# A change to a kernel

A Trainium2 kernel in raw Bass. Each change is traced through the code before it is run; then its result is given, and at the end why.

## The inputs

From the reference program:

~~~python
kernel_name = 'mk_conv_preact_d2_conv_nchw128_r4_fb5ca2'
~~~

The reference program's inputs, by name, type and shape:

~~~text
x: float32 [2, 32, 64, 64]
L0_conv_offset_w: float32 [8, 32, 3, 3]
L0_conv_offset_b: float32 [8]
L0_conv_weight_w: float32 [4, 32, 3, 3]
L0_conv_weight_b: float32 [4]
L0_conv_proj_w: float32 [32, 32, 1, 1]
L0_conv_bn_gamma: float32 [32]
L0_conv_bn_beta: float32 [32]
L1_conv_w_p: float32 [18, 32, 3, 3]
L1_conv_b_p: float32 [18]
L1_conv_w_m: float32 [9, 32, 3, 3]
L1_conv_b_m: float32 [9]
L1_conv_w_conv: float32 [32, 32, 3, 3]
~~~

## The kernel

This version passes the check below. Parts that the changes do not touch are left out, as marked.

~~~python
from contextlib import ExitStack
from itertools import zip_longest
import concourse.bass as bass
from concourse import mybir
ALU = mybir.AluOpType
ACT = mybir.ActivationFunctionType
F32 = mybir.dt.float32
I32 = mybir.dt.int32
U32 = mybir.dt.uint32
AX_X = mybir.AxisListType.X
P = 128
B, C, H, W = 2, 32, 64, 64
HW = H * W
CORNERS = P // C
WP = W + 2
FLAT = (H + 2) * WP
TT = 4
GPIX = TT * P
GROWS = GPIX // W
GB = HW // GPIX
NG = B * GB
XPARTS = 2
PT = 34
TAB = P * PT
# ... lines 25 to 29 left out
REACH = 2
SIDE = 2 * REACH + 1
WIN = SIDE * SIDE
MARGIN = P
GT = 4
DT = 9 - GT
PAIRS = 10
SPREADS = 3
CONV1 = 3 * 32 + 27
REACH1 = 5
WROWS = 2 * REACH1 + 2
XROWS = H - 1 + WROWS
XTOP = REACH1 - 1
GN_EPS = 1e-5
# ... lines 44 to 64 stand in the diff
        def psum(name, shape):
            return ctx.enter_context(nc.psum_tensor(name, shape, F32))
        def sem(name):
            return ctx.enter_context(nc.semaphore(name))
        table = [[nc.dram_tensor(f"table{l}{b}", [TAB, P], F32, kind="Internal").ap() for b in range(B)]
                 for l in range(2)]
        positions = [nc.dram_tensor(f"positions{b}", [MARGIN + TAB + MARGIN, C], F32, kind="Internal").ap()
                     for b in range(B)]
# ... lines 73 to 93 stand in the diff
        aff = sb("aff", [P, 3, 2])
        trow = sb("trow", [P, PT, P])
        coord = sb("coord", [P, 2, TT * 3 * 9])
# ... lines 97 to 105 left out
        wsoft = sb("wsoft", [P, 3, UT])
        wshift = sb("wshift", [P, 2, 2, UT * 4])
# ... lines 108 to 114 stand in the diff
        far_flag = sb("far_flag", [1, 1], I32)
        off1 = sb("off1", [P, NG])
        off1_top = sb("off1_top", [P, 1])
        off1_flag = sb("off1_flag", [1, 1], I32)
        rhat = sb("rhat", [P, 2, TT * DT, WROWS])
        rdist = sb("rdist", [P, TT * DT, WROWS])
        got_all = sb("got", [P, TT, GT * P])
# ... lines 122 to 127 left out
        wwgt = v_flat[:, 1120:1120 + 2 * UT * WIN].rearrange("p (k t n) -> p k t n", k=2, t=UT)
        rel = v_flat[:, 1520:1520 + 2 * UT * 4]
        wown = v_flat[:, 1584:1584 + UT * 4]
        prow = [sb("prow", [P, PT, C])[:],
                v_flat[:, 1616:1616 + PT * C].rearrange("p (t c) -> p t c", c=C)]
        prod = sb("prod", [P, 2, GT * P])
        anew_got = y0[:].rearrange("p g n -> p (g n)")[:, 0:TT * 9 * P].rearrange("p (t n) -> p t n", t=TT)
# ... lines 135 to 145 stand in the diff
        xcol = [y0[:, b * GB:(b + 1) * GB, :].rearrange("p a n -> p (a n)")[:, 0:XROWS * C] for b in range(B)]
        fin = ysumT[:, :, 0:P]
        fin_anew = ysumT[0:C, 0, :]
        zero = sb("zero", [P, C])
        ps_pair = psum("ps_pair", [P, 2 * GPIX])
        ps_tab = [ps_pair[:, k * GPIX:(k + 1) * GPIX] for k in range(2)]
        ps_raw = psum("ps_raw", [P, GPIX])
# ... lines 153 to 161 left out
        early_in = sem("early_in")
        later_in = sem("later_in")
# ... lines 164 to 166 left out
        slot_taken = sem("slot_taken")
# ... lines 168 to 180 left out
        logit = sem("logit")
        gate = sem("gate")
# ... lines 183 to 189 stand in the diff
        ysumT_copied = [sem(f"ysumT_copied{k}") for k in range(2)]
        y_mm = [sem(f"y_mm{k}") for k in range(2)]
# ... lines 192 to 217 left out
        again = {k: sem(f"again_{k}") for k in (
            "ready", "tab_mm", "tab_copied", "tab_out", "conv_raw", "conv_sb", "conv_mm", "conv_read", "logit",
            "gate", "index", "used", "turned", "ysumT_copied", "y_mm", "y_copied", "step", "taken", "turning")}
        again_arrived = [sem(f"again_arrived{t}") for t in range(TT)]
        anew = {k: sem(f"anew_{k}") for k in (
            "ready", "conv_raw", "conv_sb", "conv_mm", "conv_read", "logit", "gate", "index", "used", "trans",
# ... lines 224 to 235 stand in the diff
            done = sum(len(c) for c in CONVS.values())
            CONVS[kind, i] = [(done + k, bg) for k, bg in enumerate([(0, i)] if kind == "G" else UNITS[i])]
        CONV_OF = {n: (item, bg) for item, convs in CONVS.items() for n, bg in convs}
        def windows_in(m):
            return [n for n in range(NW) if n * STEPS // NW == m]
        def finished_in(m):
            done = [(1, n // TT) for n in windows_in(m) if n % TT == TT - 1]
# ... lines 243 to 248 left out
        GATHER_OPS = ((0, 1, 2, 3, 4), (5, 6, 7, 8, 9), (10, 11, 12, 13), (14,))
        def small_in(m):
            i, t = m // TT + 2, m % TT
            gather = [("G", i, k) for k in GATHER_OPS[t]] if i < NGA else []
            window = []
            for v, at in WEIGHT_STEPS.items():
                if m in at:
                    j, n = at.index(m), len(at)
                    window = [("W", v, k) for k in range(15 * j // n, 15 * (j + 1) // n)]
# ... lines 258 to 276 left out
        def shifted_view(b, g, r0, r1):
            dy, dx = g // 2, g % 2
            v = xn[C * g:C * (g + 1), b, :].rearrange("p (r c) -> p r c", c=WP)
            return v[:, 1 - dy + r0:1 - dy + r1, 1 - dx:1 - dx + W]
        def raw_view(b, g, r0, r1):
            return raw[C * g:C * (g + 1), b, :].rearrange("p (r c) -> p r c", c=W)[:, r0:r1, :]
        def table_view(tab, chunk):
            return tab.rearrange("(p t) w -> p t w", p=P)[:, chunk.start:chunk.stop, :]
# ... lines 285 to 291 stand in the diff
                for e in ("act", "pool", "dve")}
        NT = len(CHUNKS) + 2 * len(PCHUNKS)
        POOL_ADDS = {0: (2, 4, 6), 1: (2, 4)}
        ROWS_IN = {1: [0], 2: [1, 2], 3: [3, 4], 4: [5, 6], 5: [7, 8]}
# ... lines 296 to 298 left out
        def _(sp):
            for b in range(B):
                for h in range(XPARTS):
                    a, z = h * HW // XPARTS, (h + 1) * HW // XPARTS
# ... lines 303 to 310 stand in the diff
                    sp.dma_start(table_view(tab, chunk), rows_of[:, chunk.start:chunk.stop, :]).then_inc(done, 16)
            def load_columns(b):
                sp.wait_ge(tab_out[f"1{b}"], 16 * len(CHUNKS))
                sp.wait_ge(xcol_clear, b + 1)
                for h in range(2):
                    src = bass.AP(table[1][b].tensor, (WP + 1) * P, [[P, W], [WP * P, H], [1, C]])
                    dst = xcol[b][W * h:W * (h + 1), (XTOP + 1) * C:(XTOP + 1 + H) * C]
                    sp.dma_start(dst.rearrange("p (r c) -> p r c", c=C), src).then_inc(xcol_in[b], 16)
            send(table[0][0], trow, CHUNKS, 0, tab_copied, tab_out["00"])
            sp.wait_ge(pads_zero, 3)
            for b in range(B):
                for r in (0, MARGIN + TAB):
                    sp.dma_start(positions[b][r:r + MARGIN, :], zero[:]).then_inc(margin_out, 16)
            for b in range(B):
# ... lines 325 to 343 stand in the diff
            load_columns(0)
            def store(b, i, u):
                sp.wait_ge(out_copied, b * GB + i + 1)
                for t in range(TT):
                    sp.dma_start(out[b].rearrange("c h w -> c (h w)")[:, bass.ds(i * GPIX + t * P, P)],
                                 fin[C * t:C * (t + 1), u, :]).then_inc(stored[u], 16)
            for g, rows in ROWS_IN.items():
# ... lines 351 to 359 left out
            for u in range(2):
                sp.wait_ge(stored[u], 16 * TT * NG // 2)
            with sp.If(is_off(sp)):
                for b in range(B):
                    with sp.Fori(0, GB) as i:
                        sp.wait_ge(anew["out_copied"], b * GB + i + 1)
                        sp.dma_start(out[b].rearrange("c h w -> c (h w)")[:, bass.ds(i * GPIX, GPIX)],
                                     fin_anew).then_inc(anew["stored"], 16)
                sp.wait_ge(anew["stored"], 16 * NG)
        @block.gpsimd
        def _(pool):
            def normalise(l, b):
                pool.wait_ge(affine, AFFINE[l, b])
                for g, r0, r1 in SHARES[l, b]["pool"]:
                    nc.gpsimd.tensor_scalar(shifted_view(b, g, r0, r1), raw_view(b, g, r0, r1),
                                            aff[C * g:C * (g + 1), b, 0:1], aff[C * g:C * (g + 1), b, 1:2],
                                            ALU.mult, ALU.add).then_inc(norm_pool, 1)
                pool.wait_ge(norm_pool, NORM["pool"][l, b])
            def gather(tab, S, slot, t, done, into=got):
                for s in range(S):
                    k = t * S + s
                    pool.indirect_dma_start(into[t][:, s * P:(s + 1) * P], None, tab,
                                            bass.IndirectOffsetOnAxis(ap=idx[:, slot, k:k + 1], axis=0),
                                            ).then_inc(done, 16)
            nc.gpsimd.memset(xn[:, 0, :], 0.0).then_inc(pads_zero, 1)
            nc.gpsimd.memset(xn[:, 1, :], 0.0).then_inc(pads_zero, 1)
# ... lines 386 to 399 stand in the diff
                    with pool.Fori(0, n) as i:
                        pool.wait_ge(again["index"], (i if b == 0 else i + (GB - NGA)) + 1)
                        pool.sem_inc(again["taken"], 1)
                        for t in range(TT):
                            gather(table[0][b], 4, 0, t, again_arrived[t])
# ... lines 405 to 414 left out
            for b in range(B):
                pool.wait_ge(tab_out[f"1{b}"], 16 * len(CHUNKS))
                with pool.Fori(0, GB // 2) as i:
                    for u in range(2):
                        g = b * GB + 2 * i + u
                        pool.wait_ge(index, NGA + g + 1)
                        for t in range(TT):
                            pool.wait_ge(used, (NGA + g) * TT + t + 1)
                            pool.sem_inc(slot_taken, 1)
                            gather(table[1][b], GT, u, t, arrived[1][t])
            with pool.If(is_off(pool)):
                for b in range(B):
                    with pool.Fori(0, GB) as i:
                        pool.wait_ge(anew["index"], b * GB + i + 1)
                        pool.sem_inc(anew["taken"], 1)
                        for t in range(TT):
                            gather(table[1][b], 9, 0, t, anew_arrived[t],
# ... lines 432 to 439 stand in the diff
            def normalise(l, b, part=slice(None)):
                act.wait_ge(pads_zero, 3)
                act.wait_ge(affine, AFFINE[l, b])
                for g, r0, r1 in SHARES[l, b]["act"][part]:
                    nc.scalar.activation(shifted_view(b, g, r0, r1), raw_view(b, g, r0, r1), ACT.Identity,
                                         bias=aff[C * g:C * (g + 1), b, 1:2],
                                         scale=aff[C * g:C * (g + 1), b, 0:1]).then_inc(norm_act, 1)
# ... lines 447 to 454 left out
            def copy_conv(l, n, k, made, copied, n_turned=None, n_spread=None, N=None):
# ... lines 456 to 461 left out
                nc.scalar.activation(conv_out[k][0:N, :], ps_raw[0:N, :], ACT.Identity,
                                     bias=bias[l][0:N, 0:1]).then_inc(copied, 1)
            def exps(slot, n, made, done):
                act.wait_ge(made, n + 1)
                nc.scalar.activation(mod[:, slot, 0:TT * 4], shifted[:, slot, :], ACT.Exp).then_inc(done, 1)
# ... lines 467 to 469 left out
            def copy_y(k, g, folded, n_folded, done):
                act.wait_ge(folded, n_folded)
                nc.scalar.activation(y0[:, bass.ds(g, 1), :].rearrange("p a n -> p (a n)"),
                                     (ps_x[2] if k == 0 else ps_o)[:, :], ACT.Copy).then_inc(done, 1)
            def copy_conv0(n):
                copy_conv(0, n, n % 2, conv_raw, conv_sb, AT[CONV_OF[n - 2][0]] + 1 if n >= 2 else None)
            def exps0(item):
                kind, i = item
                if kind == "G":
                    exps(i % 2, AT[item], logit, gate)
                else:
                    act.wait_ge(logit, AT[item] + 1)
                    nc.scalar.activation(wshift[:, i % 2, 1, :], wshift[:, i % 2, 0, :], ACT.Exp).then_inc(gate, 1)
            def copy_sums0(k, i):
                if i >= 1:
                    act.wait_ge(y_mm[k], i)
                copy_sums(k, win_summed if k else turned, TT * (i + 1), (window_bank if k else gather_bank)[i % 2],
# ... lines 487 to 495 stand in the diff
            copy_rows(trow, P, CHUNKS[5:], 5, tab_mm, tab_copied)
            exps0(ITEMS[0])
# ... lines 498 to 511 stand in the diff
                        copy_y0(*kj)
                for item in logits_in(m):
                    exps0(item)
                for kj in finished_in(m):
                    copy_sums0(*kj)
                for n in CONV_AT.get(m, []):
# ... lines 518 to 520 left out
            with act.If(is_far(act)):
                act.wait_ge(again["ready"], 1)
                copy_rows(trow, P, CHUNKS, 0, again["tab_mm"], again["tab_copied"])
                for b, a in ((0, NGA), (1, 0)):
                    with act.Fori(a, GB) as i:
                        n = i - NGA if b == 0 else i + (GB - NGA)
                        copy_conv(0, n, 0, again["conv_raw"], again["conv_sb"], N=12)
                        exps(0, n, again["logit"], again["gate"])
                        copy_sums(0, again["turned"], TT * (n + 1), ps_x[0], again["ysumT_copied"])
# ... lines 530 to 536 stand in the diff
                                         scale=aff[:, 2, 0:1]).then_inc(gelu, 1)
            def sigmoids(g, u):
                act.wait_ge(logit, NI + g + 1)
                nc.scalar.activation(mod[:, u, :].rearrange("p (t s) -> p t s", s=9),
                                     coord[:, u, :].rearrange("p (t n) -> p t n", n=27)[:, :, 18:27],
                                     ACT.Sigmoid).then_inc(gate, 1)
# ... lines 543 to 561 left out
            def column_weights(g, u, k):
                act.wait_ge(spread_mm, SPREADS * g + k + 1)
                nc.scalar.activation(chat[u][:, k, :], ps_raw[:, :], ACT.Abs).then_inc(chat_abs, 1)
                act.wait_ge(chat_abs, SPREADS * g + k + 1)
# ... lines 566 to 578 left out
            def group(g, u, more=3, free=None):
                first = isinstance(g, int) and g == 0
                rows = ROWS_IN.get(g, []) if isinstance(g, int) else []
# ... lines 582 to 620 left out
            with act.If(is_off(act)):
                act.wait_ge(anew["ready"], 1)
                act.wait_ge(stored[0], 16 * TT * NG // 2)
                for b in range(B):
                    with act.Fori(b * GB, (b + 1) * GB) as g:
                        copy_conv(1, g, 0, anew["conv_raw"], anew["conv_sb"], N=27)
                        act.wait_ge(anew["logit"], g + 1)
                        nc.scalar.activation(mod[:, 0, :].rearrange("p (t s) -> p t s", s=9),
                                             coord[:, 0, :].rearrange("p (t n) -> p t n", n=27)[:, :, 18:27],
                                             ACT.Sigmoid).then_inc(anew["gate"], 1)
# ... lines 631 to 639 left out
        def _(pe):
# ... lines 641 to 643 left out
            def make_rows(l, b, width, chunks, n0, copied, made, banks=ps_tab):
                for c, chunk in enumerate(chunks):
# ... lines 646 to 648 left out
                    for k, t in enumerate(chunk):
                        dst = banks[n % len(banks)][:, k * width:(k + 1) * width]
                        src = xn[0:width, b, t:t + PT * (P - 1) + 1:PT]
# ... lines 652 to 662 left out
            def convolve_apart(l, b, r, made):
                v = xn[:, b, :].rearrange("p (r c) -> p r c", c=WP)
                for k in range(4):
                    ty, tx = 2 * (k // 2), 2 * (k % 2)
                    m, at = min(32, CONV1 - 32 * k), 32 * k
# ... lines 668 to 681 left out
            def start_conv(l, n, b, g, spreads=0):
                if n >= 1:
                    pe.wait_ge(conv_sb, n)
                if spreads:
                    pe.wait_ge(chat_abs, SPREADS * spreads)
# ... lines 687 to 691 left out
            def turn_item(item):
                m = AT[item]
                if m:
                    pe.wait_ge(conv_read, m)
                for j, (n, _) in enumerate(CONVS[item]):
                    pe.wait_ge(conv_sb, n + 1)
                    for t in range(TT):
                        last = nc.tensor.matmul(ps_conv[0][:, j * TT + t, :], conv_out[n % 2][0:CONV1, t * P:(t + 1) * P],
                                                foldc[0:CONV1, 0:12], start=True, stop=True)
                last.then_inc(conv_mm, 1)
# ... lines 702 to 708 left out
            def sum_windows(n):
# ... lines 710 to 712 left out
                pe.wait_ge(win_used, n + 1)
# ... lines 714 to 718 left out
            def fold_y(k, i):
                pe.wait_ge(ysumT_copied[k], i + 1)
                if i >= 1:
                    pe.wait_ge(y_copied[k], i)
                nc.tensor.matmul((ps_x[2] if k == 0 else ps_o)[:, :], fold[:], ysumT[:, k, :], start=True,
# ... lines 724 to 730 stand in the diff
            turn_item(ITEMS[0])
            make_rows(0, 0, P, CHUNKS[2:], 2, tab_copied, tab_mm)
            start_conv0(1)
# ... lines 734 to 752 stand in the diff
                if t == 0 and i >= 2:
# ... lines 754 to 761 stand in the diff
                    pe.wait_ge(far_in, 1)
                    pe.wait_ge(conv_sb, NG)
# ... lines 764 to 770 stand in the diff
                for b, a in ((0, NGA), (1, 0)):
                    with pe.Fori(a, GB) as i:
                        n = i - NGA if b == 0 else i + (GB - NGA)
                        pe.wait_ge(again["ready"], n + 1)
                        convolve(0, b, i * GROWS, again["conv_raw"])
                        pe.wait_ge(again["conv_sb"], n + 1)
                        pe.sem_inc(again["turning"], 1)
                        turn_conv(0, 0, again["conv_mm"])
                        for t in range(TT):
                            pe.wait_ge(again["used"], n * TT + t + 1)
# ... lines 781 to 784 left out
            def spread_columns(g, k):
                if SPREADS * g + k:
                    pe.wait_ge(chat_abs, SPREADS * g + k)
# ... lines 788 to 791 left out
            def interpolate(tile, pair):
                g, t = tile // TT, tile % TT
                b, n = g // GB, pair_number(g, t, pair)
                if t == 0 and pair == 0:
                    pe.wait_ge(chat_in, SPREADS * (g + 1))
# ... lines 797 to 800 left out
                for h in range(2):
                    at, tap = (t + h, 8) if pair == 2 else (t, GT + 2 * pair + h)
# ... lines 803 to 807 left out
            def turn_samples(tile):
# ... lines 809 to 820 left out
                pe.wait_ge(used, NGA * TT + tile + TT + 1)
# ... lines 822 to 826 left out
            def convolve_samples(g, bank, steps_of, tiles):
                pe.wait_ge(trans_copied, 2 * (TT * g + tiles.stop))
                b = g // GB
                for s in steps_of:
                    for t in tiles:
# ... lines 832 to 838 left out
                        else:
                            at = (g % GB) * GPIX
# ... lines 841 to 861 left out
            for g in range(NG):
# ... lines 863 to 868 left out
                rows = ROWS_IN.get(g, [])
                for t in range(TT):
# ... lines 871 to 880 left out
                    if t == 0 and g + 1 < NG:
                        if g + 2 < NG:
                            pe.wait_ge(conv_sb, NG + g + 3)
                        if rows:
                            pe.wait_ge(tab_copied, NT + len(CHUNKS) + rows[0] + 1)
# ... lines 886 to 890 left out
                    elif t == 2:
                        fill(4, 7)
                        if rows[1:]:
                            pe.wait_ge(chat_abs, SPREADS * (g + 2))
# ... lines 895 to 900 left out
                    elif t == 2 and conv:
                        if rows[1:]:
                            pe.wait_ge(tab_copied, NT + len(CHUNKS) + rows[1] + 1)
# ... lines 904 to 908 left out
                    if g == NG - 2 and t == 2:
                        pe.wait_ge(off_in, 1)
                        pe.wait_ge(chat_abs, SPREADS * NG)
                        nc.tensor.transpose(ps_raw[0:1, 0:P], off1_top[:, 0:1], idn[:]).then_inc(off_turned, 1)
# ... lines 913 to 920 left out
            with pe.If(is_off(pe)):
                for b in range(B):
                    with pe.Fori(b * GB, (b + 1) * GB) as g:
# ... lines 924 to 926 left out
                        pe.sem_inc(anew["taken"], 1)
                        turn_conv(1, 0, anew["conv_mm"])
                        for t in range(TT):
                            pe.wait_ge(anew["used"], g * TT + t + 1)
# ... lines 931 to 946 left out
        def _(dve):
            at = {"step": 0}
# ... lines 949 to 956 left out
            def loop(start, end, steps_each, body):
                first = at["step"]
# ... lines 959 to 964 left out
            def finish_affine(n, col):
# ... lines 966 to 970 left out
                if col == 2:
                    nc.vector.tensor_tensor(aff[:, 2, 1:2], bet[:], aff[:, 2, 1:2], ALU.subtract).then_inc(affine, 1)
                else:
                    nc.vector.tensor_scalar(aff[:, col, 1:2], aff[:, col, 1:2], -1.0, None,
                                            ALU.mult).then_inc(affine, 1)
# ... lines 976 to 980 left out
            def normalise(l, b):
                dve.wait_ge(affine, AFFINE[l, b])
                dve.wait_ge(pads_zero, 3)
                for g, r0, r1 in SHARES[l, b]["dve"]:
                    nc.vector.tensor_scalar(shifted_view(b, g, r0, r1), raw_view(b, g, r0, r1),
                                            aff[C * g:C * (g + 1), b, 0:1], aff[C * g:C * (g + 1), b, 1:2],
                                            ALU.mult, ALU.add).then_inc(norm_dve, 1)
            usual = dict(conv_mm=conv_mm, conv_read=conv_read, logit=logit, gate=gate, index=index)
            def coordinates(l, g, slot, n, on, taps=None):
                D = S_OF[l]
                S = taps or (4, GT)[l]
# ... lines 992 to 1018 left out
            def indices(l, slot, n, on, taps=None):
# ... lines 1020 to 1026 left out
                nc.vector.tensor_tensor(idx[:, slot, 0:N], rowidx[:, 0:N], fl[:, N:2 * N],
                                        ALU.add).then_inc(on["index"], 1)
            def softmax(slot, n, on):
                dve.wait_ge(on["gate"], n + 1)
# ... lines 1031 to 1035 left out
            def corner_weights(l, slot, n, on, taps=None):
                S = taps or (4, GT)[l]
# ... lines 1038 to 1045 left out
                else:
                    dve.wait_ge(on["gate"], n + 1)
# ... lines 1048 to 1071 left out
            def next_places(g, u, k, made):
# ... lines 1073 to 1124 left out
                elif k == 11:
                    dve.wait_ge(index, NGA + g)
# ... lines 1127 to 1132 left out
                elif k == 13:
                    dve.wait_ge(gate, n + 1)
# ... lines 1135 to 1145 left out
                elif k == 15:
                    dve.wait_ge(chain[0], made["row"])
                    nc.vector.tensor_tensor(idx[:, u, 0:N], rowidx[:, 0:N], fl[:, N:2 * N],
                                            ALU.add).then_inc(index, 1)
                elif k == 16:
                    dve.wait_ge(used, (NGA + g) * TT)
# ... lines 1152 to 1156 left out
            def weigh_rows(g, t, u, first, between=lambda k: None):
                tile = g * TT + t
                for pair in pairs_of(t):
# ... lines 1160 to 1166 left out
                    if pair < 2:
                        dst = vprod[:, t % 2].rearrange("p w (d c) -> p d w c", c=C)[:, 2 * pair:2 * pair + 2]
                        hats_of = rhat[:, u, t * DT + 2 * pair:t * DT + 2 * pair + 2, :]
                    else:
                        dst, hats_of = vlast[:], rhat[:, u, t * DT + 4:(t + 1) * DT + 5:DT, :]
                    nc.vector.tensor_tensor(
# ... lines 1173 to 1175 left out
                        hats_of.unsqueeze(3).broadcast_to([P, 2, WROWS, C]), ALU.mult).then_inc(v_read, 1)
# ... lines 1177 to 1179 left out
                nc.vector.tensor_tensor(vprod[:, t % 2, 0:half, :], vprod[:, t % 2, 0:half, :],
                                        vprod[:, t % 2, half:WROWS, :], ALU.add).then_inc(v_added, 1)
                if t % 2 == 0:
                    nc.vector.tensor_tensor(vlast[:, :, 0:half, :], vlast[:, :, 0:half, :],
                                            vlast[:, :, half:WROWS, :], ALU.add).then_inc(v_added, 1)
            def next_gather_places(i, k, made):
# ... lines 1186 to 1226 left out
                elif k == 9:
                    dve.wait_ge(index, i)
# ... lines 1229 to 1234 left out
                elif k == 11:
                    dve.wait_ge(gate, n + 1)
# ... lines 1237 to 1252 left out
                elif k == 15:
                    dve.wait_ge(chain[0], made["row"])
                    nc.vector.tensor_tensor(idx[:, u, 0:N], rowidx[:, 0:N], fl[:, N:2 * N],
                                            ALU.add).then_inc(index, 1)
                elif k == 16:
                    dve.wait_ge(used, TT * i)
# ... lines 1259 to 1263 left out
            def next_window_weights(v, k, made):
# ... lines 1265 to 1268 left out
                around = room[:, v, 0:2 * T].unsqueeze(2).broadcast_to([P, 2 * T, 4])
# ... lines 1270 to 1276 left out
                taps = square.rearrange("p (t s) y x -> p t s (y x)", s=4)
# ... lines 1278 to 1286 left out
                elif k == 2:
                    dve.wait_ge(chain[0], made["top"])
                    nc.vector.tensor_tensor(wshift[:, v % 2, 0, 0:N].rearrange("p (t s) -> p t s", s=4), logits,
                                            top.unsqueeze(2).broadcast_to([P, T, 4]), ALU.subtract).then_inc(logit, 1)
# ... lines 1291 to 1303 left out
                elif k == 6:
                    dve.wait_ge(gate, n + 1)
# ... lines 1306 to 1335 left out
                elif k == 14:
                    if v >= 2:
                        dve.wait_ge(win_used, TT * sum(map(len, UNITS[:v - 1])))
                    dve.wait_ge(chain[0], made["hats"])
                    made["wwgt"] = mark(nc.vector.tensor_tensor(wwgt[:, v % 2, 0:T, :], taps[:, :, 0, :],
                                                                taps[:, :, 1, :], ALU.add))
# ... lines 1342 to 1354 stand in the diff
                    into[:, t % 2, 0:S * P].rearrange("p (n c) -> p n c", c=C),
                    came[:, t, 0:S * P].rearrange("p (n c) -> p n c", c=C),
                    wgt[:, slot, 4 * S * t:4 * S * (t + 1)].unsqueeze(2).broadcast_to([P, 4 * S, C]),
                    ALU.mult).then_inc(done, 1)
# ... lines 1359 to 1361 left out
            nc.vector.memset(far[:], 0.0).then_inc(used, TT)
            for b in range(B):
                for k in range(GB):
                    if k % (GB // XPARTS) == 0:
                        dve.wait_ge(x_in[b][k // (GB // XPARTS)], 16 * CORNERS)
                    last = nc.vector.bn_stats(stats[:, b * GB + k, :], raw[:, b, k * GPIX:(k + 1) * GPIX])
                link(last)
                aggregate(b)
# ... lines 1370 to 1386 stand in the diff
                t = m % TT
                if m >= 2:
                    dve.wait_ge(turned, m - 1)
                weigh(4, t, m // TT % 2, arrived[0][t], 16 * 4 * (m // TT + 1), used)
            made, done = {}, {}
            for m in range(STEPS):
# ... lines 1393 to 1403 left out
                for place, n in enumerate(windows):
                    if unit_of(n)[1] == 0 and n:
                        dve.wait_ge(chain[0], done["wwgt"])
# ... lines 1407 to 1424 left out
            with dve.If(is_far(dve)):
# ... lines 1426 to 1429 left out
                def turn(b, i):
                    n = i - NGA if b == 0 else i + (GB - NGA)
                    places(0, b * GB + i, 0, n, on)
                    for t in range(TT):
                        if t >= 2:
                            dve.wait_ge(again["turned"], TT * n + t - 1)
                        weigh(4, t, 0, again_arrived[t], 16 * 4 * (n + 1), again["used"])
                    dve.wait_ge(again["y_copied"], n + 1)
                    nc.vector.bn_stats(stats[:, bass.ds(b * GB + i, 1), :].rearrange("p a n -> p (a n)"),
                                       y0[:, bass.ds(b * GB + i, 1), :].rearrange("p a n -> p (a n)"),
                                       ).then_inc(again["ready"], 1)
                loop(NGA, GB, 14, lambda i: turn(0, i))
# ... lines 1442 to 1448 stand in the diff
            def add_layer0(b, groups):
                def statistics(k, there, n):
                    dve.wait_ge(there, n)
                    return nc.vector.bn_stats(stats[:, b * GB + k, :], raw[:, b, k * GPIX:(k + 1) * GPIX])
# ... lines 1453 to 1537 left out
def _lay_out(inputs):
    import numpy as np
    f = {k: np.asarray(v) for k, v in inputs.items()}
    def taps(w):
        n = w.shape[0]
        full = np.zeros((n, C, 4, 4), w.dtype)
        full[:, :, :3, :3] = w
        v = full.reshape(n, C, 2, 2, 2, 2)
        return np.ascontiguousarray(v.transpose(3, 5, 1, 2, 4, 0).reshape(P, 4, n))
    ow, ob = f["L0_conv_offset_w"], f["L0_conv_offset_b"]
    conv_w0 = np.concatenate([ow[1::2], ow[0::2], f["L0_conv_weight_w"]], 0)
    conv_w0 = np.concatenate([conv_w0, np.zeros((20, C, 3, 3), np.float32)], 0)
    bias0 = np.concatenate([ob[1::2], ob[0::2], f["L0_conv_weight_b"], np.zeros(CONV1 - 12, np.float32)])[:, None]
    conv_w1 = np.concatenate([f["L1_conv_w_p"], f["L1_conv_w_m"], np.zeros((5, C, 3, 3), np.float32)], 0)
    bias1 = np.concatenate([f["L1_conv_b_p"], f["L1_conv_b_m"], np.zeros(CONV1 - 27, np.float32)])[:, None]
    conv_fold = np.tile(np.eye(32, 27, dtype=np.float32), (CORNERS, 1))
    proj = f["L0_conv_proj_w"][:, :, 0, 0]
    wc = f["L1_conv_w_conv"].reshape(C, C, 9).transpose(1, 2, 0)
    w4 = np.concatenate([wc] * CORNERS, 0)
    p = np.arange(P)
    col = (p % W).astype(np.float32)[:, None]
    grid0 = np.zeros((P, 12), np.float32)
    grid0[:, 0:4] = col
    k = np.arange(9)
    grid1 = np.zeros((P, 27), np.float32)
    grid1[:, 0:9] = (k // 3)[None, :]
    grid1[:, 9:18] = col + (k % 3)[None, :]
    grid2 = grid1.copy()
    grid1[:, GT:9] = REACH1 + (p // W)[:, None]
    columns = np.zeros((P - CONV1, GPIX), np.float32)
    columns[-2], columns[-1] = 1.0, np.arange(GPIX) % W
    spread = np.zeros((P, SPREADS, P), np.float32)
# ... lines 1570 to 1575 left out
    wd = f["L1_conv_w_conv"].reshape(C, C, 9)[:, :, GT:GT + 4].transpose(2, 1, 0).reshape(4 * C, C)
    steps1 = np.broadcast_to(np.arange(WROWS, dtype=np.float32), (P, WROWS))
    t = np.arange(NG * TT)
    rows = (2 * (t % (HW // P))[None, :] + (p // W)[:, None]).astype(np.float32)
    rooms = np.zeros((P, len(UNITS), 2 * UT), np.float32)
    for v, unit in enumerate(UNITS):
        n = TT * len(unit)
# ... lines 1583 to 1596 stand in the diff
    from concourse import mybir as _mybir
    from concourse.bass_utils import run_bass_kernel_spmd as _run
    nc = _bacc.Bacc("TRN2", target_bir_lowering=False, num_devices=1)
    arrays, args = {}, []
    for name, a in _lay_out(inputs).items():
# ... lines 1602 to 1608 left out
~~~

## The check

Each version is built for the chip and then run in the instruction-level simulator with its race detector on. The run must end, and the outputs must be finite and agree with the reference within bounds. A version can fail by a data race, a semaphore race, a deadlock, NaN or inf, wrong values, a read of memory that it has not written, or a refusal by the build. The simulator fills memory that was never written with NaN and refuses most reads of bytes that still belong to an earlier tile.

## Change 1, to the kernel above

~~~diff
--- before.py
+++ after.py
@@ -44,21 +44,31 @@
 BN_EPS = 1e-5
 FAR = float(REACH)
 FAR1 = float(REACH1)
-NGA = 6
+NGA = 5
 STEPS = NGA * TT
-UNITS = [[(0, 6), (0, 7)], [(1, 0), (1, 1)], [(1, 2), (1, 3)], [(1, 4), (1, 5)], [(1, 6), (1, 7)]]
+UNITS = [[(0, 5), (0, 6)], [(0, 7)], [(1, 0), (1, 1)], [(1, 2), (1, 3)], [(1, 4), (1, 5)], [(1, 6), (1, 7)]]
 WGROUPS = [bg for unit in UNITS for bg in unit]
 NW = TT * len(WGROUPS)
 UT = 2 * TT
-ITEMS = [("G", 0), ("W", 0), ("G", 1), ("G", 2), ("W", 1), ("G", 3), ("W", 2), ("G", 4), ("W", 3), ("G", 5), ("W", 4)]
+WLONG = (SIDE + GROWS - 2) * C
+ITEMS = [("G", 0), ("W", 0), ("G", 1), ("G", 2), ("W", 1), ("W", 2), ("G", 3), ("W", 3), ("G", 4), ("W", 4), ("W", 5)]
 NI = len(ITEMS)
-TURN_AT = {0: [("W", 1)], 3: [("G", 3)], 4: [("W", 2)], 7: [("G", 4)], 8: [("W", 3)], 11: [("G", 5)], 13: [("W", 4)]}
-CONV_AT = {1: [7], 2: [8], 3: [9], 5: [10], 6: [11], 7: [12], 9: [13], 10: [14], 11: [15]}
-WEIGHT_STEPS = {1: (1, 2, 3), 2: (5, 6, 7, 8), 3: (9, 10, 11, 12), 4: (14, 15, 16, 17)}
-FAR_AT = 20
-def build(nc, x, conv_w0, conv_w1, bias0, bias1, grid0, grid1, grid2, rows, rooms, steps, steps1, columns,
-          spread, conv_fold, w4, wd, gamma, beta, ident,
-          fold_proj, out):
+EARLY_ITEMS = 4
+TURN_AT = {0: [("W", 1)], 2: [("W", 2)], 3: [("G", 3)], 5: [("W", 3)], 7: [("G", 4)], 8: [("W", 4)], 11: [("W", 5)]}
+CONV_AT = {0: [6], 1: [7], 2: [8], 3: [9], 4: [10], 5: [11], 6: [12], 7: [13], 8: [14], 9: [15]}
+WEIGHT_STEPS = {1: (1, 2), 2: (3, 4), 3: (6, 7, 8), 4: (9, 10, 11), 5: (12, 13, 14, 15)}
+FAR_AT = 16
+EARLY = dict(ident=P, conv_w0=4 * 32, conv_fold=27, grid0=12, rows=NG * TT, rooms=len(UNITS) * 2 * UT, steps=SIDE,
+             bias0=1)
+LATER = dict(fold_proj=P, conv_w1=4 * 32, grid1=27, grid2=27, w4=9 * C, steps1=WROWS, spread=SPREADS * P, wd=C,
+             gamma=1, beta=1, bias1=1)
+def parts(tile, widths):
+    at, views = 0, {}
+    for name, n in widths.items():
+        views[name] = tile[:, at:at + n]
+        at += n
+    return views
+def build(nc, x, early, later, columns, out):
     with ExitStack() as ctx:
         def sb(name, shape, dt=F32):
             return ctx.enter_context(nc.sbuf_tensor(name, shape, dt))
@@ -73,21 +83,24 @@
         raw = sb("raw", [P, B, HW])
         xn = sb("xn", [P, B, FLAT])
         y0 = sb("y0", [P, NG, GPIX])
-        wconv = [sb(f"wconv{l}", [P, 4, 32]) for l in range(2)]
-        bias = [sb(f"bias{l}", [CONV1, 1]) for l in range(2)]
-        foldc = sb("foldc", [P, 27])
+        early_sb = sb("early", [P, sum(EARLY.values())])
+        later_sb = sb("later", [P, sum(LATER.values())])
+        first_of, later_of = parts(early_sb, EARLY), parts(later_sb, LATER)
+        wconv = [v.rearrange("p (k n) -> p k n", k=4) for v in (first_of["conv_w0"], later_of["conv_w1"])]
+        bias = [first_of["bias0"], later_of["bias1"]]
+        foldc = first_of["conv_fold"]
         conv_out = [sb(f"conv_out{k}", [P, GPIX]) for k in range(2)]
-        grid = [sb("grid0", [P, 12]), sb("grid1", [P, 27]), sb("grid2", [P, 27])]
-        rowpos = sb("rowpos", [P, NG * TT])
-        step = sb("step", [P, SIDE])
-        step1 = sb("step1", [P, WROWS])
-        spr = sb("spr", [P, SPREADS, P])
-        w4sb = sb("w4sb", [P, 9, C])
-        wdsb = sb("wdsb", [P, C])
-        gam = sb("gam", [P, 1])
-        bet = sb("bet", [P, 1])
-        idn = sb("idn", [P, P])
-        fold = sb("fold", [P, P])
+        grid = [first_of["grid0"], later_of["grid1"], later_of["grid2"]]
+        rowpos = first_of["rows"]
+        step = first_of["steps"]
+        step1 = later_of["steps1"]
+        spr = later_of["spread"].rearrange("p (k n) -> p k n", k=SPREADS)
+        w4sb = later_of["w4"].rearrange("p (s n) -> p s n", s=9)
+        wdsb = later_of["wd"]
+        gam = later_of["gamma"]
+        bet = later_of["beta"]
+        idn = first_of["ident"]
+        fold = later_of["fold_proj"]
         stats = sb("stats", [P, NG, 6])
         mv = sb("mv", [P, 3, 2])
         std = sb("std", [P, 3])
@@ -108,7 +121,7 @@
         shifted = sb("shifted", [P, 2, TT * 4])
         mod = sb("mod", [P, 2, TT * 9])
         modn = sb("modn", [P, TT * 9])
-        room = sb("room", [P, len(UNITS), 2 * UT])
+        room = first_of["rooms"].rearrange("p (v n) -> p v n", v=len(UNITS))
         far = sb("far", [P, len(UNITS)])
         far1 = sb("far1", [P, 1])
         far_top = sb("far_top", [1, 1])
@@ -135,11 +148,14 @@
         anew_prod = trow[:].rearrange("p t w -> p (t w)")[:, 0:2 * 9 * P].rearrange("p (k n) -> p k n", k=2)
         ysumT = sb("ysumT", [P, 2, GPIX])
         shared = sb("shared", [P, (TT + 2) * WIN * C])
-        window = [shared[:, t * WIN * C:(t + 1) * WIN * C] for t in range(TT)]
-        wprod = [shared[:, (TT + k) * WIN * C:(TT + k + 1) * WIN * C] for k in range(2)]
+        window = [shared[:, k * SIDE * WLONG:(k + 1) * SIDE * WLONG].rearrange("p (y n) -> p y n", y=SIDE)
+                  for k in range(2)]
         sampT = shared[:, 0:9 * GPIX].rearrange("p (s n) -> p s n", s=9)
+        samples1 = sb("samples1", [P, GT + 2, GPIX])
+        samples1_flat = samples1[:].rearrange("p s n -> p (s n)")
+        wprod = [samples1_flat[:, k * WIN * C:(k + 1) * WIN * C] for k in range(2)]
         samples = [shared[:, 0:(GT + 2) * GPIX].rearrange("p (s n) -> p s n", s=GT + 2),
-                   sb("samples1", [P, GT + 2, GPIX])[:]]
+                   samples1[:]]
         y_flat = y0[:].rearrange("p g n -> p (g n)")
         chat = [flat[:, at:at + SPREADS * GPIX].rearrange("p (k n) -> p k n", k=SPREADS)
                 for flat, at in ((shared, (GT + 2) * GPIX), (y_flat, XROWS * C))]
@@ -183,7 +199,7 @@
         index = sem("index")
         arrived = [[sem(f"arrived{l}{t}") for t in range(TT)] for l in range(2)]
         used = sem("used")
-        win_in = [sem(f"win_in{t}") for t in range(TT)]
+        win_in = [sem(f"win_in{k}") for k in range(2)]
         win_used = sem("win_used")
         win_summed = sem("win_summed")
         turned = sem("turned")
@@ -224,12 +240,6 @@
             "trans_copied", "out_mm", "out_copied", "stored", "step", "taken")}
         anew_arrived = [sem(f"anew_arrived{t}") for t in range(TT)]
         block = ctx.enter_context(nc.Block())
-        EARLY = [(idn[:], ident), (wconv[0][:], conv_w0), (bias[0][:], bias0), (grid[0][:], grid0),
-                 (foldc[:], conv_fold), (rowpos[:], rows), (room[:], rooms), (step[:], steps)]
-        LATER = [(fold[:], fold_proj), (wconv[1][:], conv_w1), (bias[1][:], bias1), (grid[1][:], grid1),
-                 (w4sb[:], w4), (grid[2][:], grid2), (step1[:], steps1), (spr[:], spread), (wdsb[:], wd),
-                 (conv_out[0][CONV1:P, :], columns), (conv_out[1][CONV1:P, :], columns)]
-        LATER += [(dst[64 * g:64 * (g + 1), :], src) for g in range(2) for dst, src in ((gam, gamma), (bet, beta))]
         AT = {item: m for m, item in enumerate(ITEMS)}
         CONVS = {}
         for kind, i in ITEMS:
@@ -285,7 +295,7 @@
         SHARES = {(0, 0): {"act": [(0, 0, H), (2, 0, 34)], "pool": [], "dve": [(1, 0, H), (3, 0, H), (2, 34, H)]},
                   (1, 0): {"act": [(0, 0, H), (2, 0, 8)], "pool": [(1, 0, H), (2, 8, 16)],
                            "dve": [(3, 0, H), (2, 16, H)]},
-                  (0, 1): {"act": [(0, 0, H), (1, 0, H)], "pool": [], "dve": [(2, 0, H), (3, 0, H)]},
+                  (0, 1): {"act": [(0, 0, H)], "pool": [], "dve": [(1, 0, H), (2, 0, H), (3, 0, H)]},
                   (1, 1): {"act": [(g, r, r + H // 2) for g in range(CORNERS) for r in (0, H // 2)],
                            "pool": [], "dve": []}}
         NORM = {e: {lb: sum(len(SHARES[other][e]) for other in SHARES if other <= lb) for lb in SHARES}
@@ -303,8 +313,9 @@
                     for g in range(CORNERS):
                         sp.dma_start(raw[C * g:C * (g + 1), b, a:z],
                                      x[b].rearrange("c h w -> c (h w)")[:, a:z]).then_inc(x_in[b][h], 16)
-            for dst, src in LATER:
-                sp.dma_start(dst, src).then_inc(later_in, 16)
+            sp.dma_start(later_sb[:], later).then_inc(later_in, 16)
+            for k in range(2):
+                sp.dma_start(conv_out[k][CONV1:P, :], columns).then_inc(later_in, 16)
             def send(tab, rows_of, chunks, n0, copied, done):
                 for c, chunk in enumerate(chunks):
                     sp.wait_ge(copied, n0 + c + 1)
@@ -325,19 +336,15 @@
                 send(positions[b][MARGIN:MARGIN + TAB, :], prow[b], PCHUNKS, len(CHUNKS) + b * len(PCHUNKS),
                      tab_copied, tab_out[f"positions{b}"])
             sp.wait_ge(margin_out, 64)
-            for n in range(NW):
-                b, g = WGROUPS[n // TT]
-                t = n % TT
-                if n % TT == 0 and (n == 0 or WGROUPS[n // TT - 1][0] != b):
+            for n, (b, g) in enumerate(WGROUPS):
+                if n == 0 or WGROUPS[n - 1][0] != b:
                     sp.wait_ge(tab_out[f"positions{b}"], 16 * len(PCHUNKS))
-                if n >= TT:
-                    sp.wait_ge(win_used, n - TT + 1)
-                for h in range(P // W):
-                    i = (g * TT + t) * (P // W) + h
-                    first = MARGIN + (1 - REACH) * WP + i + 1 - REACH
-                    src = bass.AP(positions[b].tensor, first * C, [[WP * C, W], [WP * C, SIDE], [1, SIDE * C]])
-                    sp.dma_start(window[t][W * h:W * (h + 1), :].rearrange("p (y n) -> p y n", y=SIDE),
-                                 src).then_inc(win_in[t], 16)
+                if n >= 2:
+                    sp.wait_ge(win_used, TT * (n - 1))
+                for h in range(2):
+                    first = MARGIN + (1 - REACH) * WP + g * GROWS + h + 1 - REACH
+                    src = bass.AP(positions[b].tensor, first * C, [[WP * C, W], [WP * C, SIDE], [1, WLONG]])
+                    sp.dma_start(window[n % 2][W * h:W * (h + 1)], src).then_inc(win_in[n % 2], 16)
             with sp.If(is_far(sp)):
                 send(table[0][1], trow, CHUNKS, 0, again["tab_copied"], again["tab_out"])
             send(table[1][0], trow, CHUNKS, NT, tab_copied, tab_out["10"])
@@ -386,14 +393,16 @@
             nc.gpsimd.memset(zero[:], 0.0).then_inc(pads_zero, 1)
             pool.wait_ge(pads_zero, 3)
             pool.wait_ge(tab_out["00"], 16 * len(CHUNKS))
+            def fetch(g, u):
+                pool.wait_ge(index, g + 1)
+                for t in range(TT):
+                    pool.wait_ge(used, g * TT + t + 1)
+                    pool.sem_inc(slot_taken, 1)
+                    gather(table[0][0], 4, u, t, arrived[0][t])
             with pool.Fori(0, NGA // 2) as i:
                 for u in range(2):
-                    g = 2 * i + u
-                    pool.wait_ge(index, g + 1)
-                    for t in range(TT):
-                        pool.wait_ge(used, g * TT + t + 1)
-                        pool.sem_inc(slot_taken, 1)
-                        gather(table[0][0], 4, u, t, arrived[0][t])
+                    fetch(2 * i + u, u)
+            fetch(NGA - 1, (NGA - 1) % 2)
             with pool.If(is_far(pool)):
                 pool.wait_ge(again["tab_out"], 16 * len(CHUNKS))
                 for b, n in ((0, GB - NGA), (1, GB)):
@@ -432,8 +441,7 @@
                                    [anew_got[:, k, :] for k in range(TT)])
         @block.scalar
         def _(act):
-            for dst, src in EARLY:
-                act.dma_start(dst, src).then_inc(early_in, 16)
+            act.dma_start(early_sb[:], early).then_inc(early_in, 16)
             def root(n, col):
                 act.wait_ge(gn_var, n)
                 nc.scalar.activation(std[:, col:col + 1], mv[:, col, 1:2], ACT.Sqrt).then_inc(gn_std, 1)
@@ -487,9 +495,9 @@
                           ysumT_copied[k])
             def copy_y0(k, i):
                 copy_y(k, y_index(k, i), y_mm[k], i + 1, y_copied[k])
-            act.wait_ge(early_in, 16 * len(EARLY))
             root(1, 0)
             normalise(0, 0)
+            act.wait_ge(early_in, 16)
             copy_conv0(0)
             copy_rows(trow, P, CHUNKS[:5], 0, tab_mm, tab_copied)
             root(2, 1)
@@ -498,14 +506,13 @@
             copy_conv0(1)
             copy_rows(prow[0], C, PCHUNKS, len(CHUNKS), tab_mm, tab_copied)
             copy_conv0(2)
+            copy_conv0(3)
+            copy_conv0(4)
+            exps0(ITEMS[1])
             normalise(0, 1)
-            exps0(ITEMS[1])
+            exps0(ITEMS[2])
             copy_rows(prow[1], C, PCHUNKS, len(CHUNKS) + len(PCHUNKS), tab_mm, tab_copied)
-            copy_conv0(3)
-            exps0(ITEMS[2])
-            copy_conv0(4)
             copy_conv0(5)
-            copy_conv0(6)
             for m in range(STEPS):
                 if m:
                     for kj in finished_in(m - 1):
@@ -530,7 +537,7 @@
                         copy_y(0, b * GB + i, again["y_mm"], n + 1, again["y_copied"])
             root(3, 2)
             act.wait_ge(affine, AFFINE["bn"])
-            act.wait_ge(later_in, 16 * len(LATER))
+            act.wait_ge(later_in, 48)
             def gelus(a, z):
                 for g in range(a, z):
                     nc.scalar.activation(y0[:, g, :], y0[:, g, :], ACT.Gelu, bias=aff[:, 2, 1:2],
@@ -724,7 +731,7 @@
                                  stop=True).then_inc(y_mm[k], 1)
             def start_conv0(n):
                 start_conv(0, n, *CONV_OF[n][1])
-            pe.wait_ge(early_in, 16 * len(EARLY))
+            pe.wait_ge(early_in, 16)
             normalised(0, 0)
             start_conv0(0)
             make_rows(0, 0, P, CHUNKS[:2], 0, tab_copied, tab_mm)
@@ -734,19 +741,22 @@
             make_rows(0, 0, C, PCHUNKS, len(CHUNKS), tab_copied, tab_mm)
             start_conv0(2)
             turn_item(ITEMS[1])
+            start_conv0(3)
+            start_conv0(4)
+            turn_item(ITEMS[2])
             normalised(0, 1)
-            start_conv0(3)
             make_rows(0, 1, C, PCHUNKS, len(CHUNKS) + len(PCHUNKS), tab_copied, tab_mm)
-            turn_item(ITEMS[2])
-            start_conv0(4)
             turn_item(ITEMS[3])
             start_conv0(5)
-            start_conv0(6)
+            pe.wait_ge(later_in, 48)
             pe.wait_ge(tab_copied, NT)
             for m in range(STEPS):
                 i, t = m // TT, m % TT
-                for n in windows_in(m):
+                for k, n in enumerate(windows_in(m)):
                     sum_windows(n)
+                    if k == 0:
+                        for item in TURN_AT.get(m, []):
+                            turn_item(item)
                 if m:
                     for kj in finished_in(m - 1):
                         fold_y(*kj)
@@ -754,8 +764,6 @@
                     pe.wait_ge(ysumT_copied[0], i - 1)
                 pe.wait_ge(used, TT + m + 1)
                 sum_gathers(gather_bank[i % 2], t, turned)
-                for item in TURN_AT.get(m, []):
-                    turn_item(item)
                 for n in CONV_AT.get(m, []):
                     start_conv0(n)
                 if m == FAR_AT + 1:
@@ -764,7 +772,6 @@
                     nc.tensor.transpose(ps_raw[0:1, 0:P], far1[:, 0:1], idn[:]).then_inc(far_turned, 1)
             for kj in finished_in(STEPS - 1):
                 fold_y(*kj)
-            pe.wait_ge(later_in, 16 * len(LATER))
             with pe.If(is_far(pe)):
                 pe.wait_ge(again["ready"], 1)
                 make_rows(0, 1, P, CHUNKS, 0, again["tab_copied"], again["tab_mm"])
@@ -1342,13 +1349,14 @@
             def weigh_window(n):
                 t = n % TT
                 v, at_tile = unit_of(n)
-                dve.wait_ge(win_in[t], 32 * (n // TT + 1))
+                dve.wait_ge(win_in[n // TT % 2], 32 * (n // TT // 2 + 1))
                 if n >= 2:
                     dve.wait_ge(win_summed, n - 1)
-                nc.vector.tensor_tensor(wprod[t % 2].rearrange("p (n c) -> p n c", c=C),
-                                        window[t].rearrange("p (n c) -> p n c", c=C),
-                                        wwgt[:, v % 2, at_tile, :].unsqueeze(2).broadcast_to([P, WIN, C]),
-                                        ALU.mult).then_inc(win_used, 1)
+                nc.vector.tensor_tensor(
+                    wprod[t % 2].rearrange("p (y x c) -> p y x c", y=SIDE, c=C),
+                    window[n // TT % 2][:, :, 2 * t * C:(2 * t + SIDE) * C].rearrange("p y (x c) -> p y x c", c=C),
+                    wwgt[:, v % 2, at_tile, :].rearrange("p (y x) -> p y x", y=SIDE).unsqueeze(3).broadcast_to(
+                        [P, SIDE, SIDE, C]), ALU.mult).then_inc(win_used, 1)
             def weigh(S, t, slot, come, n_come, done, came=got_all, into=prod):
                 dve.wait_ge(come, n_come)
                 nc.vector.tensor_tensor(
@@ -1370,17 +1378,19 @@
                 if b == 0:
                     finish_affine(1, 0)
                     normalise(0, 0)
-            dve.wait_ge(early_in, 16 * len(EARLY))
+            dve.wait_ge(early_in, 16)
             coordinates(0, 0, 0, 0, usual)
             indices(0, 0, 0, usual)
             finish_affine(2, 1)
             corner_weights(0, 0, 0, usual)
-            normalise(0, 1)
             first = {}
-            for k in range(15):
+            for k in range(6):
                 next_window_weights(0, k, first)
             coordinates(0, 1, 1, AT["G", 1], usual)
             indices(0, 1, AT["G", 1], usual)
+            normalise(0, 1)
+            for k in range(6, 15):
+                next_window_weights(0, k, first)
             corner_weights(0, 1, AT["G", 1], usual)
             dve.wait_ge(chain[0], first["wwgt"])
             def weigh_tile(m):
@@ -1442,7 +1452,7 @@
                 loop(0, GB, 14, lambda i: turn(1, i))
                 dve.wait_ge(again["ready"], 2 * GB - NGA + 1)
                 chain[0], at["step"] = dve_step, main
-            dve.wait_ge(later_in, 16 * len(LATER))
+            dve.wait_ge(later_in, 48)
             dve.wait_ge(y_stats, NG)
             aggregate(2)
             finish_affine(3, 2)
@@ -1583,14 +1593,17 @@
         a = (unit[0][0] * GB + unit[0][1]) * TT
         rooms[:, v, 0:n], rooms[:, v, n:2 * n] = H - 1 - col, H - 1 - rows[:, a:a + n]
     steps = np.arange(-REACH, REACH + 1, dtype=np.float32)
-    twice = lambda v: np.ascontiguousarray(np.concatenate([v, v])[:, None])
-    named = dict(x=f["x"], conv_w0=taps(conv_w0), conv_w1=taps(conv_w1), bias0=bias0, bias1=bias1, grid0=grid0,
+    around = lambda v: np.tile(v, CORNERS)[:, None]
+    whole = lambda v: np.concatenate([v, np.zeros((P - len(v), 1), np.float32)])
+    named = dict(conv_w0=taps(conv_w0), conv_w1=taps(conv_w1), bias0=whole(bias0), bias1=whole(bias1), grid0=grid0,
                  grid1=grid1, grid2=grid2, rows=rows, rooms=rooms, steps=np.broadcast_to(steps, (P, SIDE)), steps1=steps1,
-                 columns=columns, spread=spread, conv_fold=conv_fold, w4=w4, wd=wd,
-                 gamma=twice(f["L0_conv_bn_gamma"]), beta=twice(f["L0_conv_bn_beta"]),
+                 spread=spread, conv_fold=conv_fold, w4=w4, wd=wd,
+                 gamma=around(f["L0_conv_bn_gamma"]), beta=around(f["L0_conv_bn_beta"]),
                  ident=np.eye(P, dtype=np.float32),
                  fold_proj=np.tile(proj.T, (CORNERS, CORNERS)))
-    return {k: np.ascontiguousarray(v) for k, v in named.items()}
+    packed = {pack: np.concatenate([named[name].reshape(P, n) for name, n in widths.items()], 1)
+              for pack, widths in (("early", EARLY), ("later", LATER))}
+    return {k: np.ascontiguousarray(v) for k, v in dict(x=f["x"], **packed, columns=columns).items()}
 def kernel(**inputs):
     import numpy as _np
     import concourse.bacc as _bacc
~~~

### Trace

1. Hunks in order.
   - Constants: `NGA` 6→5, `STEPS` 24→20, six `UNITS`, the second with one group; new `ITEMS`, `TURN_AT`, `CONV_AT`, `WEIGHT_STEPS`, `FAR_AT`; packs `EARLY`/`LATER`.
   - SBUF: constants become views of `early_sb`/`later_sb`; `room` becomes a view.
   - `window` becomes two long slots in `shared`; `wprod` moves into `samples1`; `win_in` becomes two semaphores.
   - `EARLY`/`LATER` lists go; `SHARES[0,1]` gives group 1 to DVE.
   - SP: one packed load, one window pair per group.
   - Pool: `fetch`, with a fifth fetch after the loop.
   - ACT: one early load, its wait moved after `normalise(0, 0)`; prologue reordered.
   - PE: prologue reordered, turns placed after the first window, `later_in` wait earlier.
   - DVE: `weigh_window` reads a sliding slice; prologue split at op 6.
   - Host: packed arrays.

2. Window geometry. `WLONG = (SIDE + GROWS - 2) * C` = 11·32 = 352, so a slot is 5·352 = 1760 floats and two take 3520 of the 4800 in `shared`. The old start used i = 8g + 2t + h; the new start uses `g * GROWS + h`, and the slice `2 * t * C:(2 * t + SIDE) * C` adds 2t. At t = 3 it ends at 11·C = 352. The same bytes are selected. The furthest position is 128 − 66 + 56 + 67·66 + 10 = 4550, below 4608, and the lowest is 61. In bounds.

3. Can window loads overtake reads? Group n waits `win_used, TT * (n - 1)`: group 2 waits for 4, all of group 0; group 10 waits for 36, through group 8. Slot n%2 is therefore free. The reader waits `32 * (n // TT // 2 + 1)`: groups 0 and 1 need 32, group 2 needs 64, group 10 needs 192. The Trainium skill warns, in the DMA page, that two transfers sharing a semaphore can satisfy partial counts; here the wait is for the full total of both halves, and the next pair is issued only after those reads. Closed.

4. `wprod` needs 1600 floats of `samples1`'s 3072. `samples1` was formerly reached only through `samples[1]`, a layer-1 buffer. Its later handover is in lines left out; nothing printed contradicts it.

5. Packed constants. `early` is 128+128+27+12+64+96+5+1 = 461 columns, in one DMA, so 16 is the full count. `later` plus two `columns` DMAs give 48. ACT before its early wait reads only `raw`, `aff` and `mv`. `whole` pads the biases to 128 rows. Closed.

6. Conv numbering: G0:0, W0:1,2, G1:3, G2:4, W1:5, W2:6,7, G3:8, W3:9,10, G4:11, W4:12,13, W5:14,15. That is 16 = NG. `copy_conv0(n)` waits for the turn of conv n−2's item. Conv 6 (m=0) needs G2, turned in the prologue; conv 7 (m=1) needs W1, turned at m=0; conv 8 (m=2) needs W2, turned earlier at m=2 after `conv_sb` 8, which ACT gives at m=1; conv 11 (m=5) needs W3, turned at m=5; conv 14 (m=8) needs W4, turned at m=8; conv 15 (m=9) needs W4. No cycle there.

7. Does the turn between windows block DVE? At m=0 windows are 0, 1, 2. Window 2 waits `win_summed` 1, which PE gives before the turn; window 3, at m=1, waits for 2. W1's turn needs `conv_read` 4 from G2's ops on DVE at m=0, ops 0 to 4; the exact op is left out, so this stays only plausible. At m=3 the turn of G3 needs W2's read at m=3, and window 8 waits only for window 6's sum.

8. Weight deadlines. Unit 1 starts at window 8 (m=3), W1 ends m=2; unit 2 at window 12 (m=5), W2 ends m=4; unit 3 at 20 (m=9), W3 ends m=8; unit 4 at 28 (m=12), W4 ends m=11; unit 5 at 36 (m=16), W5 ends m=15. All in time. `FAR_AT` 16 is after W5.

9. Prologue. W0's logits are at op 2, its gate wait at op 6; ACT runs `exps0(ITEMS[1])` after `copy_conv0(4)`, which needs PE's turn of W0 only. DVE then asks for G1's turn, which PE gives after conv 4. Whether W0's `conv_read` comes before op 6 is not printed, but its logits are consumed at op 2.

10. The one-group unit. Which widths does W1 use? `_lay_out` sets `n = TT * len(unit)`, 4 for unit 1, and fills `rooms[:, v, 0:n]` and `n:2 * n`; DVE reads `room[:, v, 0:2 * T]`, so T must match, T = 4. `T`'s definition is left out, but this layout and the slices `0:T` fix it. `turn_item` likewise turns only one conv for W1, four tiles.

11. DVE at op 2 writes `wshift[:, v % 2, 0, 0:N].rearrange("p (t s) -> p t s", s=4)` from `[P, T, 4]`, so N = 16. ACT's `exps0` for a "W" item takes the whole row: `nc.scalar.activation(wshift[:, i % 2, 1, :], wshift[:, i % 2, 0, :], ACT.Exp)`, 32 columns, as `wshift` is `[P, 2, 2, UT * 4]` with UT = 8.

12. Were columns 16:32 of slot 1 written earlier? W0 uses slot 0. W1 is the first user of slot 1; W3, which fills all 32, comes at m=6. Before the change every unit held two groups, so N was always 32. `wshift` is its own `sb` tensor, not a view, and no printed line clears it; the memset printed before the statistics is of `far`. A few DVE lines left out could hold a clear, but none is shown. So ACT reads 16 never-written columns on all partitions at m=1.

13. Would the values matter? The exponentials in 16:32 become NaN in a part that the `0:T` weight ops do not use, and W3 overwrites it. The output would likely stay finite; the fault is the read itself.

14. Remaining: Pool's loop fetches groups 0 to 3, then `fetch(4, 0)`; the far replay uses GB − NGA = 3 and GB. `SHARES` still covers four groups, and `NORM` is computed from it.

15. Weighing: geometry, semaphores and turn order hold as far as printed. The read of `wshift` slot 1 columns 16:32 is met on every schedule at W1's exponential. The forecast is a read of unwritten memory, with hidden clearing as the main way for it to pass.

Verdict before the run: it reads memory that it has not written, or goes out of bounds (chance of passing: 24 in 100).

### Result

The version read memory that it had not written, or went out of bounds.

~~~text
RuntimeError: Attempt to read data for sbuf tensor wshift (id: 29) accessed memory that's partially uninitialized
~~~

## Trying a fix

Steps 11 and 12 found this fault. The message's `wshift`, "partially uninitialized", fits slot 1: W1 writes 16 of its 32 logit columns, and `exps0` reads all 32. The id 29 only labels the tensor. The exponential needs the unit's own width.

~~~diff
--- before.py
+++ after.py
@@ -488,5 +488,7 @@
                 else:
                     act.wait_ge(logit, AT[item] + 1)
-                    nc.scalar.activation(wshift[:, i % 2, 1, :], wshift[:, i % 2, 0, :], ACT.Exp).then_inc(gate, 1)
+                    N = 4 * TT * len(UNITS[i])
+                    nc.scalar.activation(wshift[:, i % 2, 1, 0:N], wshift[:, i % 2, 0, 0:N],
+                                         ACT.Exp).then_inc(gate, 1)
             def copy_sums0(k, i):
                 if i >= 1:
~~~

For W1, N becomes 4 * 4 * 1 = 16, exactly the columns DVE writes; the other five units keep 32. Semaphore counts and space stay the same. The exponentials in 16:32 are no longer written, so a full-width reader in the left-out DVE ops would fail next; the printed `0:N` and `0:T` slices make that unlikely. Later faults, such as the handover of `samples1`, could still have been hidden by the early stop. Chance of passing: 80 in 100.

The patched version passed the check.

The pass confirms that trimming the exponential cures the fault: ACT now reads and writes only the columns DVE filled, with no wait added and no part of the change given up. It also shows that no left-out op reads the untouched exponentials too early, and that the feared `samples1` fault does not appear in the simulator; the patched version was not run on a chip. Clearing `wshift` before its first use is another possible mend.

## Why change 1 failed

The check's rule decides: every byte that an activation like this `ACT.Exp` reads must have been written, even if its result is unused. Before the change every unit held two groups, so the same full-row read found all its columns filled.

Only the checker objects. The patched version never writes the exponentials of the tail for W1 and still passes, so nothing read them before W3 rewrote them. A chip run of the failing version would put unused values there; not run.

The trace in hindsight. Steps 10 to 12 decided the case and hold: the short unit's width against ACT's full row, in a slot with no earlier user.

Steps 10 and 12 rested partly on left-out lines (the definition of `T`, a possible clear of `wshift`); the message names only the tensor, but together with the pass of a patch that changes nothing except the width of that exponential it settles that DVE writes 16 columns for W1 and that no clear covered the tail. Step 13's claim that the extra exponentials go unused is borne out by the patched version's pass.

Steps 4, 7 and 9 left doubts on the `samples1` handover, on `conv_read` for the turn at m=0 and on W0's read before op 6. The patched version keeps all of that code, so in the simulator none of them is a fault.

To carry over. When a change makes one work unit shorter than the rest, compare the width every producer writes with the width every consumer reads, above all at the first use of each buffer slot, where no fuller earlier unit has filled the tail.
